# A change to a kernel

A Trainium2 kernel in Tile. Each change is traced through the code before it is run; then its result is given, and at the end why.

## The inputs

From the reference program:

~~~python
kernel_name = 'mk_conv_seq_d4_conv_nchw512_2cd87b'
~~~

The reference program's inputs, by name, type and shape:

~~~text
x: float32 [4, 512, 32, 32]
L0_conv_Wp: float32 [1536, 512]
L0_conv_bp: float32 [1536]
L0_conv_Wo: float32 [512, 512]
L0_conv_bo: float32 [512]
L1_conv_wq: float32 [64, 512]
L1_conv_bq: float32 [64]
L1_conv_wk: float32 [64, 512]
L1_conv_bk: float32 [64]
L1_conv_wv: float32 [512, 512]
L1_conv_bv: float32 [512]
L1_conv_gamma: float32 [1]
L2_conv_norm_w: float32 [512]
L2_conv_w_qkv: float32 [1536, 512]
L2_conv_b_qkv: float32 [1536]
L2_conv_w_proj: float32 [512, 512]
L2_conv_b_proj: float32 [512]
L3_conv_norm_w: float32 [512]
L3_conv_norm_b: float32 [512]
L3_conv_qkv_w: float32 [1536, 512]
L3_conv_qkv_b: float32 [1536]
L3_conv_proj_w: float32 [512, 512]
L3_conv_proj_b: float32 [512]
~~~

## The kernel

This version passes the check below. Parts that the changes do not touch are left out, as marked.

~~~python
import itertools
from contextlib import ExitStack, nullcontext
import numpy as np
import concourse.bacc as bacc
import concourse.bass as bass
import concourse.tile as tile
from concourse import mybir
from concourse._compat import with_exitstack
from concourse.bass_utils import run_bass_kernel_spmd
from concourse.masks import make_identity
F32 = mybir.dt.float32
AF = mybir.ActivationFunctionType
ALU = mybir.AluOpType
AX = mybir.AxisListType
P = 128
B = 4
C = 512
S = 1024
NC = C // P
NT = S // P
TB = 512
NTB = S // TB
QT = TB // P
M = 64
GROUP = 16
LIMIT = 1e18
COLS = [
# ... lines 28 to 37 left out
COL = {}
for _name, _n in COLS:
    COL[_name] = sum(n for _, n in COLS[: len(COL)])
NCOLS = sum(n for _, n in COLS)
@with_exitstack
def general_path(ctx: ExitStack, tc: tile.TileContext, d: dict, out: bass.AP):
    nc = tc.nc
    const = ctx.enter_context(tc.tile_pool(name="const", bufs=1))
    xpool = ctx.enter_context(tc.tile_pool(name="xpool", bufs=1))
    wpool = ctx.enter_context(tc.tile_pool(name="wpool", bufs=1))
    work = ctx.enter_context(tc.tile_pool(name="work", bufs=1))
    small = ctx.enter_context(tc.tile_pool(name="small", bufs=4))
    PSUM = bass.MemoryType.PSUM
    ps_acc = ctx.enter_context(tc.tile_pool(name="ps_acc", bufs=2, space=PSUM))
    ps_sc = ctx.enter_context(tc.tile_pool(name="ps_sc", bufs=2, space=PSUM))
    ps_tr = ctx.enter_context(tc.tile_pool(name="ps_tr", bufs=2, space=PSUM))
    def acc_tile():
        return ps_acc.tile([P, TB], F32, tag="acc", name="acc")
    def load_wqkv(src, split=False):
        t = wpool.tile([P, NC, 3 * C], F32, tag="wqkv", name="wqkv")
        v = src.rearrange("(c p) o -> p c o", p=P)
        if split:
            return t, v
        nc.sync.dma_start(t, v)
        return t
    def load_wo(src):
        t = wpool.tile([P, NC, C], F32, tag="wo", name="wo")
        nc.sync.dma_start(t, src.rearrange("(c p) o -> p c o", p=P))
        return t
    xs = [xpool.tile([P, NC, S], F32, tag=f"x{b}", name=f"x{b}") for b in range(B)]
    xin = d["x"].rearrange("b (c p) s -> b p c s", p=P)
    xout = out.rearrange("b (c p) s -> b p c s", p=P)
    cols = const.tile([P, NCOLS], F32, name="cols")
# ... lines 71 to 78 left out
    wqk1 = work.tile([P, NC, 2 * M], F32, tag="xn", bufs=2, name="wqk1")
    nc.sync.dma_start(wqk1, d["wqk1"].rearrange("(c p) o -> p c o", p=P))
    wv1 = work.tile([P, NC, C], F32, tag="xn", bufs=2, name="wv1")
    nc.sync.dma_start(wv1, d["wv1"].rearrange("(c p) o -> p c o", p=P))
    bq1 = const.tile([M, 1], F32, name="bq1")
    nc.sync.dma_start(bq1, d["bq1"])
    bk1 = const.tile([P, M], F32, name="bk1")
    nc.sync.dma_start(bk1, d["bk1"].partition_broadcast(P))
    gamma = const.tile([P, 1], F32, name="gamma")
    nc.sync.dma_start(gamma, d["gamma"].partition_broadcast(P))
    ident = const.tile([P, P], F32, name="ident")
    make_identity(nc, ident)
    ones = const.tile([P, P], F32, name="ones")
    nc.vector.memset(ones, 1.0)
    eps = const.tile([P, 1], F32, name="eps")
    nc.vector.memset(eps, 1e-5)
    gmat = const.tile([P, P // GROUP, GROUP], F32, name="gmat")
# ... lines 96 to 104 left out
    def col(name, c, p0=0, p1=P):
        return cols[p0:p1, COL[name] + c : COL[name] + c + 1]
    def project_qkv(wqkv, bias, scale, src):
        q = work.tile([P, NC, S], F32, tag="q", name="q")
        k = work.tile([P, NC, S], F32, tag="k", name="k")
        v = work.tile([P, NT, C], F32, tag="v", name="v")
        for tb in range(NTB):
# ... lines 112 to 139 left out
    def attention(b, q, k, v, heads, bias, wo, bo, hooks, last):
# ... lines 141 to 145 left out
        def head_rows(h):
            if hd >= P:
                return [h * nk + i for i in range(nk)], 0, P
            per = P // hd
            return [h // per], (h % per) * hd, (h % per + 1) * hd
        def scores(i):
            qb, h, t = items[i]
            chunks, p0, p1 = head_rows(h)
            ps = ps_sc.tile([P, S], F32, tag="sc", name="sc")
# ... lines 155 to 162 left out
            nmax = small.tile([P, 1], F32, tag="nmax", name="nmax")
            nc.vector.tensor_reduce(nmax, ps, AX.X, ALU.max, negate=True)
            pr = work.tile([P, S], F32, tag="pr", bufs=2, name="pr")
            rs = small.tile([P, 1], F32, tag="rs", name="rs")
            nc.scalar.activation(pr, ps, AF.Exp, bias=nmax, accum_out=rs)
            ri = small.tile([P, 1], F32, tag="ri", name="ri")
# ... lines 169 to 171 left out
        def transposes(i):
            qb, h, t = items[i]
            if t == 0:
                pts[qb, h] = [
                    work.tile([P, NT // 2, TB], F32, tag="pt", bufs=3, name="pt") for _ in range(2)
                ]
            pr = probs.pop(i)
            for half in range(2):
                ps = ps_tr.tile([P, NT // 2, P], F32, tag="tr", name="tr")
# ... lines 181 to 187 left out
        def values(qb, h):
            pt = pts.pop((qb, h))
            if h == 0:
                ots[qb] = work.tile([P, NC, TB], F32, tag="ot", name="ot")
# ... lines 192 to 220 left out
        while i < n + 2 or due:
# ... lines 222 to 234 left out
            i += 1
    def attention_layer(wqkv, wo, bias, bo, heads, norm=None, after_qkv=None, last=False):
        scale = float(C // heads) ** -0.5
        steps = NTB * heads * QT
        ready = {}
        def normed(b, tb):
            ready[b, tb] = norm(b, tb)
# ... lines 242 to 260 left out
    bv1 = work.tile([P, C], F32, tag="pr", bufs=2, name="bv1")
    nc.sync.dma_start(bv1, d["bv1"].partition_broadcast(P))
    def softplus(z, e, u, l):
        nc.vector.scalar_tensor_tensor(e, z, -1.0, z, ALU.mult, ALU.min)
        nc.scalar.activation(e, e, AF.Exp)
        nc.vector.tensor_scalar(u, e, 1.0, None, ALU.add)
        nc.scalar.activation(l, u, AF.Ln)
        nc.vector.scalar_tensor_tensor(u, u, 1.0, e, ALU.subtract, ALU.subtract)
        nc.vector.tensor_tensor(l, l, u, ALU.subtract)
        nc.vector.scalar_tensor_tensor(z, z, 0.0, l, ALU.max, ALU.add)
    def linear_attention(b):
        x = xs[b]
        qbuf = work.tile([P, NC, S], F32, tag="q", name="qbuf")
        qf = qbuf[:M, 0, :]
        for tb in range(NTB):
# ... lines 276 to 283 left out
        kbuf = work.tile([P, 4, NT, M], F32, tag="k", name="kbuf")
        kf = kbuf[:, 0]
        ps = acc_tile()
# ... lines 287 to 295 left out
        v = work.tile([P, NT, C], F32, tag="v", name="v1")
# ... lines 297 to 304 left out
        gate = small.tile([P, NC], F32, tag="gate", name="gate")
        gsum = small.tile([P, NC], F32, tag="gsum", name="gsum")
# ... lines 307 to 310 left out
        kv = work.tile([M, C], F32, tag="pt", bufs=3, name="kv")
        ps = acc_tile()
# ... lines 313 to 317 left out
        ksum = small.tile([M, M], F32, tag="ksum", bufs=2, name="ksum")
        ps = acc_tile()
# ... lines 320 to 324 left out
        for tb in range(NTB):
# ... lines 326 to 328 left out
            rd = work.tile([M, TB], F32, tag="pt", bufs=3, name="rd")
# ... lines 330 to 340 left out
    def layer_norm(b, tb):
        x = xs[b][:, :, bass.ts(tb, TB)]
        xn = work.tile([P, NC, TB], F32, tag="xn", bufs=2, name="ln")
        mean = acc_tile()
        for c in range(NC):
            nc.tensor.matmul(mean, lhsT=ones, rhs=x[:, c, :], start=(c == 0), stop=(c == NC - 1))
        for c in range(NC):
            nc.vector.scalar_tensor_tensor(
                xn[:, c, :], mean, -1.0 / C, x[:, c, :], ALU.mult, ALU.add
            )
        var = acc_tile()
        for c in range(NC):
            sq = work.tile([P, TB], F32, tag="sq", bufs=2, name="sq")
            nc.scalar.activation(sq, xn[:, c, :], AF.Square)
            nc.tensor.matmul(var, lhsT=ones, rhs=sq, start=(c == 0), stop=(c == NC - 1))
        rstd = work.tile([P, TB], F32, tag="sq", bufs=2, name="rstd")
        nc.scalar.activation(rstd, var, AF.Sqrt, bias=eps, scale=1.0 / C)
        nc.vector.reciprocal(rstd, rstd)
        for c in range(NC):
            nc.vector.scalar_tensor_tensor(
                xn[:, c, :], xn[:, c, :], col("nw2", c), rstd, ALU.mult, ALU.mult
            )
        return xn
# ... lines 364 to 369 left out
    def group_norm(b, tb):
        x = xs[b]
        if tb == 0:
            stats = small.tile([P, NC, NTB, nc.vector.BN_STATS_DIM], F32, tag="st", bufs=1, name="st")
            mv = small.tile([P, NC, 2], F32, tag="mv", bufs=1, name="mv")
# ... lines 375 to 383 left out
            gs = small.tile([P, NC, 2], F32, tag="gs", bufs=1, name="gs")
            nc.vector.tensor_copy(gs.rearrange("p c s -> p (c s)"), ps[:, : 2 * NC])
            gm, gv = gs[:, :, 0], gs[:, :, 1]
            dm = small.tile([P, NC], F32, tag="dm", bufs=1, name="dm")
# ... lines 388 to 391 left out
            a = small.tile([P, NC], F32, tag="ga", bufs=2, name="ga")
            sh = small.tile([P, NC], F32, tag="gb", bufs=2, name="gb")
            nc.vector.tensor_tensor(a, ps[:, :NC], gv, ALU.add)
            nc.scalar.activation(a, a, AF.Sqrt, bias=eps)
            nc.vector.reciprocal(a, a)
            nc.vector.tensor_tensor(a, a, cols[:, COL["nw3"] : COL["nw3"] + NC], ALU.mult)
            nc.vector.tensor_tensor(sh, gm, a, ALU.mult)
# ... lines 399 to 401 left out
        xn = work.tile([P, NC, TB], F32, tag="xn", bufs=2, name="gn")
# ... lines 403 to 411 left out
def plain_path(ctx: ExitStack, tc: tile.TileContext, d: dict, out: bass.AP, count):
    nc = tc.nc
    const = ctx.enter_context(tc.tile_pool(name="const", bufs=1))
    xpool = ctx.enter_context(tc.tile_pool(name="xpool", bufs=1))
    wpool = ctx.enter_context(tc.tile_pool(name="wpool", bufs=1))
    work = ctx.enter_context(tc.tile_pool(name="work", bufs=1))
    small = ctx.enter_context(tc.tile_pool(name="small", bufs=2))
    PSUM = bass.MemoryType.PSUM
    dram = ctx.enter_context(tc.tile_pool(name="dram", bufs=1, space=bass.MemoryType.DRAM))
    ps_acc = ctx.enter_context(tc.tile_pool(name="ps_acc", bufs=4, space=PSUM))
    ps_sc = ctx.enter_context(tc.tile_pool(name="ps_sc", bufs=2, space=PSUM))
    def acc_tile():
        return ps_acc.tile([P, TB], F32, tag="acc", name="acc")
    def two_tile(name):
        return ps_sc.tile([P, 2, TB], F32, tag="sc", name=name)
    def row_tile(name):
        return work.tile([P, TB], F32, tag="row", bufs=3, name=name)
    def pt_tile(name):
        return work.tile([P, 2, TB], F32, tag="pt", bufs=4, name=name)
    def sum_tile(name):
        return work.tile([P, 2, TB], F32, tag="sum", bufs=2, name=name)
    def many_tile(name):
        return work.tile([P, NC, TB], F32, tag="many", name=name)
    def v_tiles():
        return [work.tile([P, 2, C], F32, tag=f"v{i}", name=f"v{i}") for i in range(NT // 2)]
    def q_tiles():
        return [chunks_tile(f"q{tb}", f"q{tb}") for tb in range(NTB)]
    def chunks_tile(tag, name, bufs=1):
        return work.tile([P, NC, TB], F32, tag=tag, bufs=bufs, name=name)
    def load_wqkv(src):
        t = wpool.tile([P, NC, 3 * C], F32, tag="wqkv", name="wqkv")
        nc.sync.dma_start(t, src.rearrange("(c p) o -> p c o", p=P))
        return t
    def load_wo(src):
        t = wpool.tile([P, NC, C], F32, tag="wo", name="wo")
        nc.sync.dma_start(t, src.rearrange("(c p) o -> p c o", p=P))
        return t
    def load_bias(bv, wo, tiles, row=None):
        w = wo.rearrange("(c p) i -> p c i", p=P)
        if row is None:
            row = row_tile("bv")
        nc.sync.dma_start(row, bv.partition_broadcast(P))
        for i, t in enumerate(tiles):
            nc.sync.dma_start(t, w[:, 2 * i : 2 * i + 2, :])
        return row, tiles
    def weighted_bias(name, loaded):
        row, tiles = loaded
        bo = small.tile([P, NC], F32, tag=name, bufs=1, name=name)
        for c in range(NC):
            w = tiles[c // 2][:, c % 2, :]
            nc.vector.scalar_tensor_tensor(
                w, w, 1.0, row, ALU.mult, ALU.mult, accum_out=bo[:, c : c + 1]
            )
        if name in COL:
            nc.vector.tensor_tensor(bo, bo, cols[:, COL[name] : COL[name] + NC], ALU.add)
        return bo
    xs, homes = {}, {}
    def x_tile(b):
        xs[b] = xpool.tile([P, NC, S], F32, tag="x", bufs=2, name=f"x{b}")
        return xs[b]
    def away(b):
        homes[b] = dram.tile([P, NC, S], F32, tag=f"home{b}", bufs=1, name=f"home{b}")
        nc.sync.dma_start(homes[b], xs.pop(b))
    def back(b):
        nc.sync.dma_start(x_tile(b), homes.pop(b))
    xin = d["x"].rearrange("b (c p) s -> b p c s", p=P)
    xout = out.rearrange("b (c p) s -> b p c s", p=P)
    wqkv0 = wpool.tile([P, NC, 3 * C], F32, tag="wqkv", name="wqkv")
# ... lines 480 to 484 left out
    cols = const.tile([P, NCOLS], F32, name="cols")
# ... lines 486 to 494 left out
    block1 = chunks_tile("xn", "block1", 2)
    wqk1 = block1[:, 0, :].rearrange("p (c o) -> p c o", c=NC)
    nc.sync.dma_start(wqk1, d["wqk1"].rearrange("(c p) o -> p c o", p=P))
    feat = block1[:, 1:3, :].rearrange("p a s -> p (a s)")
    kv = block1[:, 3, :]
    bv1 = const.tile([P, C], F32, name="bv1")
    nc.sync.dma_start(bv1, d["bv1"].partition_broadcast(P))
    bqk1 = const.tile([P, 1], F32, name="bqk1")
    nc.sync.dma_start(bqk1, d["bqk1"])
    gamma = const.tile([P, 1], F32, name="gamma")
    nc.sync.dma_start(gamma, d["gamma"].partition_broadcast(P))
    ident = const.tile([P, P], F32, name="ident")
    make_identity(nc, ident)
    ones = const.tile([P, P], F32, name="ones")
    nc.vector.memset(ones, 1.0)
    eps = const.tile([P, 1], F32, name="eps")
    nc.vector.memset(eps, 1e-5)
    UNITS = B * NTB * (NC + 1 + NC)
    tops = const.tile([P, 2, UNITS], F32, name="tops")
    nc.vector.memset(tops, 0.0)
    unit = itertools.count()
    gmat = const.tile([P, P // GROUP, GROUP], F32, name="gmat")
    nc.vector.memset(gmat, 1.0 / GROUP)
# ... lines 518 to 525 left out
    def col(name, c, p0=0, p1=P):
        return cols[p0:p1, COL[name] + c : COL[name] + c + 1]
    def product(ps, lhs, rhs):
        for c in range(NC):
            nc.tensor.matmul(ps, lhsT=lhs(c), rhs=rhs(c), start=(c == 0), stop=(c == NC - 1))
# ... lines 531 to 533 left out
    def tick():
        for item in later:
            item[0] -= 1
        while later and later[0][0] <= 0:
            later.pop(0)[1]()
    def slot():
        tick()
        if pieces:
            pieces.pop(0)()
    idle = lambda: None
    soon = lambda: tc.high_priority(offset=300)
    def both(*fs):
        return lambda: [f() for f in fs]
    def flush():
        while later:
            later.pop(0)[1]()
        while pieces:
            pieces.pop(0)()
    def invert(rd, ps):
        nc.vector.reciprocal(rd, ps)
        n, m = next(unit), rd.shape[0]
        for i, t in enumerate((ps, rd)):
            closing[:] = [nc.vector.tensor_reduce(tops[:m, i, n : n + 1], t, AX.X, ALU.max).ins]
    def sum_inputs(tiles, inputs):
        t = tiles
        nc.vector.tensor_tensor(t[0], inputs(0, 1), inputs(0, 0), ALU.subtract)
        nc.vector.tensor_tensor(t[1], inputs(1, 1), t[0], ALU.subtract)
        nc.vector.tensor_tensor(t[2], inputs(1, 1), inputs(0, 1), ALU.subtract)
        last = nc.vector.tensor_tensor(t[3], inputs(1, 0), t[1], ALU.subtract)
        summed[:] = [last.ins]
        return t
    def sum_weights(s, w):
        nc.gpsimd.tensor_tensor(s[0], w(1, 0), w(1, 1), ALU.add)
        nc.gpsimd.tensor_tensor(s[1], s[0], w(0, 0), ALU.subtract)
        nc.gpsimd.tensor_tensor(s[2], w(0, 0), w(1, 0), ALU.subtract)
        nc.gpsimd.tensor_tensor(s[3], w(0, 1), s[1], ALU.subtract)
        return s
    def block_sums(w):
        s = sum_tile("ws").rearrange("p a (c m) -> p (a c) m", m=P)
        return sum_weights([s[:, 2 * i : 2 * i + 2, :] for i in range(4)], w)
    def tokens_moving(ps, w, x, m, o, start, stop):
        nc.tensor.matmul(
            ps, lhsT=w[:, m, :], rhs=x[:, m, :], start=start, stop=stop, skip_group_check=True
        )
    def seven_products(
        n, weights, inputs, bias, dst, sums, ws=None, matmul=tokens_moving, view=lambda ps: ps,
        slots=0, first=False, done=lambda tb, o: None,
    ):
        stt = nc.vector.scalar_tensor_tensor
        one, five, seven, made = {}, {}, {}, {}
        inner = lambda o: block_sums(lambda i, j: weights(i, j, o))
        def mult(o, ps, w, x, start=True, stop=True, ms=(0, 1)):
            for m in ms:
                matmul(ps, w, x, m, o, start and m == 0, stop and m == 1)
        def join(out, ps, i, o, other):
            with soon():
                if bias is None:
                    nc.vector.tensor_tensor(out, view(ps), other, ALU.add)
                else:
                    joined[:] = [stt(out, view(ps), bias(i, o), other, ALU.add, ALU.add).ins]
        def p1(o, ms=(0, 1)):
            if 0 in ms:
                one[o] = acc_tile()
            mult(o, one[o], weights(0, 0, o), inputs(0, 0), stop=False, ms=ms)
            if 1 in ms:
                nc.scalar.copy(dst(0, 1, o), view(one[o]))
        def p2(o, ms=(0, 1)):
            mult(o, one[o], weights(0, 1, o), inputs(1, 0), start=False, ms=ms)
            if 1 in ms and bias is None:
                nc.scalar.copy(dst(0, 0, o), view(one.pop(o)))
            elif 1 in ms:
                nc.scalar.activation(dst(0, 0, o), one.pop(o), AF.Identity, bias=bias(0, o))
        def p3(o):
            mult(o, five[o], made[o][3], inputs(1, 1), start=False)
            join(dst(0, 1, o), five.pop(o), 0, o, dst(0, 1, o))
            done(1, o)
        def p4(o):
            mult(o, seven[o], weights(1, 1, o), t[3], start=False)
            join(dst(1, 0, o), seven.pop(o), 1, o, dst(0, 1, o))
            done(0, o)
        def p5(o):
            five[o] = acc_tile()
            mult(o, five[o], made[o][0], t[0], stop=False)
            join(dst(1, 1, o), five[o], 1, o, dst(1, 1, o))
        def p6(o):
            ps = acc_tile()
            mult(o, ps, made[o][1], t[1])
            with soon():
                nc.vector.tensor_tensor(dst(0, 1, o), dst(0, 1, o), view(ps), ALU.add)
        def p7(o):
            seven[o] = acc_tile()
            mult(o, seven[o], made[o][2], t[2], stop=False)
            with soon():
                nc.vector.tensor_tensor(dst(1, 1, o), dst(0, 1, o), view(seven[o]), ALU.add)
# ... lines 628 to 667 left out
    def weights_moving(ps, w, x, m, o, start, stop):
        for r in range(2):
            nc.tensor.matmul(
                ps[:, bass.ts(r, C // 2)], lhsT=x[:, m, bass.ts(2 * o + r, P)], rhs=w[:, m, :],
                start=(start and r == 0), stop=stop, skip_group_check=True,
            )
    def keys_first(ps, w, x, m, o, start, stop):
        nc.tensor.matmul(
            ps, lhsT=x[:, m, bass.ts(o, P)], rhs=w[:, m, :], start=start, stop=stop,
            skip_group_check=True,
        )
# ... lines 679 to 694 left out
    def project_qkv(wqkv, bias, src, vt, room, first=False, between=lambda: None):
        q = q_tiles()
        k = work.tile([P, NC, S], F32, tag="k", name="k")
        inputs = lambda j, tb: src(tb)[:, 2 * j : 2 * j + 2, :]
        made = []
        def sums():
            with tc.issue_after(closing.pop()) if closing else nullcontext():
                made.extend(sum_inputs([pt_tile("t") for _ in range(4)], inputs))
            return made
# ... lines 704 to 718 left out
    def output_sums(wo):
        t = work.tile([P, 4, NC // 2, C // 2], F32, tag="os", bufs=1, name="os")
        return sum_weights(
            [t[:, i] for i in range(4)],
            lambda i, j: wo[:, 2 * j : 2 * j + 2, i * C // 2 : (i + 1) * C // 2],
        )
    def attention(b, q, key, v, heads, scale, wo, os, bo, hooks={}, last=False, end=None, plain=False):
# ... lines 726 to 733 left out
        half = lambda i: slice(i * P // 2, (i + 1) * P // 2)
# ... lines 735 to 771 left out
                        parts_of[qb] = many_tile("sums")
# ... lines 773 to 820 left out
            rds[qb, g] = row_tile("rd")
            invert(rds[qb, g], ps)
        def sum_shared(us):
# ... lines 824 to 833 left out
            rd = row_tile("rd")
            invert(rd[:m], ps[:m])
            spread = work.tile([P, NC, TB], F32, tag="rds", name="rds")
            home = dram.tile(
# ... lines 838 to 849 left out
        def normalise_shared(us):
            with tc.issue_after(summed[0] if us[-1] == steps[-1][:2] else adds[-1]):
                for u in us:
                    normalise(*u)
        def normalise(qb, g):
            rd = rds.pop((qb, g))
            o = ots[qb][:, g, :]
            source = outs.pop((qb, g))[0] if (qb, g) in outs else o
            nc.vector.tensor_tensor(o, source, rd, ALU.mult)
            xv = x[:, g, bass.ts(qb, TB)]
            with tc.issue_after(exps[-1]):
                nc.scalar.activation(xv, xv, AF.Identity, bias=bo[:, g : g + 1])
        def finish(qb, o, ps):
            xv = x[:, o, bass.ts(qb, TB)]
            nc.vector.tensor_tensor(xv, ps, xv, ALU.add)
            if last:
                nc.sync.dma_start(xout[b, :, o, bass.ts(qb, TB)], xv)
        def project_out(qb):
# ... lines 868 to 873 left out
            two = work.tile([P, 2, TB], F32, tag="ou", bufs=1, name="ou")
            d, e = (view(two[:, i, :]) for i in range(2))
            t = work.tile([P, 3, 2, n], F32, tag="oi", bufs=1, name="oi")
            t = [t[:, i] for i in range(3)] + [inputs(0, 1)]
            ps = {}
            def mult(i, w, t, start=True, stop=True):
                if start:
                    ps[i] = acc_tile()
                for m, o in itertools.product(range(2), range(2)):
                    nc.tensor.matmul(
                        ps[i][:, bass.ts(o, n)], lhsT=w[:, m, bass.ts(o, P)], rhs=t[:, m, :],
                        start=(start and m + o == 0), stop=(stop and m == 1), skip_group_check=True,
                    )
            def add(i, out, *others):
                for a in (view(ps[i]), *others):
                    nc.vector.tensor_tensor(out, out, a, ALU.add)
            def finish(i, tb, *args):
                add(*args)
                if last:
                    nc.sync.dma_start(
                        xout[b, :, 2 * i : 2 * i + 2, qb * TB + tb * n : qb * TB + (tb + 1) * n],
                        xv(i, tb),
                    )
# ... lines 897 to 899 left out
            def second():
                mult(1, w(0, 1), inputs(1, 0), start=False)
                finish(0, 0, 1, xv(0, 0))
                mult(6, os[1], t[1])
                add(6, d)
            def third():
                mult(7, os[2], t[2], stop=False)
                nc.vector.tensor_tensor(e, d, view(ps[7]), ALU.add)
                mult(5, os[0], t[0], stop=False)
                finish(1, 1, 5, xv(1, 1), e)
            def fourth():
                mult(7, w(1, 1), t[3], start=False)
                finish(1, 0, 7, xv(1, 0), d)
                mult(5, os[3], inputs(1, 1), start=False)
                finish(0, 1, 5, xv(0, 1), d)
            return second, third, fourth
        def project_out_plain(qb):
            ot = ots.pop(qb)
            for a in range(0, NC, 2):
                two = {o: acc_tile() for o in (a, a + 1)}
                for cs in (range(NC - 1), (NC - 1,)):
                    for o, c in itertools.product(two, cs):
                        nc.tensor.matmul(
                            two[o], lhsT=wo[:, c, bass.ts(o, P)], rhs=ot[:, c, :],
                            start=(c == 0), stop=(c == NC - 1),
                        )
                for o, ps in two.items():
                    finish(qb, o, ps)
# ... lines 928 to 944 left out
        per = 2 if pair else 1
        parts = []
        for m in range(0, len(steps) + 2, per):
# ... lines 948 to 950 left out
            for n in range(m, m + per):
                if n >= 2:
# ... lines 953 to 972 left out
                    elif final and not pair and not us:
                        normalise(qb, g)
                    if n - 2 == len(steps) - 1 and end is not None:
                        flush()
                        end_program(qb)
# ... lines 978 to 996 left out
    def one_head(b, q, ws, acc, xn, sums, v, scale, bias, room, between, parts):
        x = xs[b]
        wide = wpool.tile([P, NC, C], F32, tag="wo", name="pts")
# ... lines 1000 to 1004 left out
        def exp(tb, o):
            pt = pts[tb * NC + o]
            nc.scalar.activation(pt, pt, AF.Exp, scale=scale)
            taken.append(pt)
            if len(taken) > 1:
                nc.vector.tensor_tensor(acc, acc if len(taken) > 2 else taken[0], pt, ALU.add)
        seven_products(
            NC,
            lambda i, j, o: q[i][:, 2 * j : 2 * j + 2, :],
            lambda j, tb: xn[tb][:, 2 * j : 2 * j + 2, :],
            None,
            lambda i, tb, o: pts[tb * NC + o][:, i, :],
            lambda: sums,
# ... lines 1018 to 1021 left out
        def row_sums():
            rows = two_tile("rowsum")
            for t in range(NTB):
                nc.tensor.matmul(
                    rows[:, t, :], lhsT=ones, rhs=acc[:, t, :], start=True, stop=True
                )
            return rows
        def add_block(m, tb, t, source, quotient):
            nc.vector.tensor_tensor(t, source, quotient, ALU.mult)
            xv = x[:, m, bass.ts(tb, TB)]
            nc.vector.scalar_tensor_tensor(xv, t, bias[:, m : m + 1], xv, ALU.add, ALU.add)
        flush()
        between()
        if parts:
            rds = chunks_tile("q0", "rd")
            for k, (qb, m) in enumerate(itertools.product(range(NTB), range(NC))):
                if parts:
                    parts.pop(0)()
                out = acc_tile()
                for i, j in enumerate(order):
                    nc.tensor.matmul(
                        out, lhsT=v[j // 2][:, j % 2, bass.ts(m, P)], rhs=pts[j][:, qb, :],
                        start=(i == 0), stop=(i == NT - 1),
                    )
                if k == 0:
# ... lines 1047 to 1056 left out
        ws = [quarter(t) for t in (xn[1][:, 2:4, :], room[1][:, :2, :], room[1][:, 2:4, :])]
        ts = [chunks_tile("q0", "ts"), room[0], None, chunks_tile("q1", "ts")]
        weights = lambda i, j: [v[2 * j + m // 2][:, m % 2, i * n : (i + 1) * n] for m in range(4)]
        inputs = lambda j, tb: [pts[4 * j + m][:, tb, :] for m in range(4)]
# ... lines 1061 to 1065 left out
        ps = {}
        def each(out, a, b, op):
            for args in zip(out, a, b):
                nc.vector.tensor_tensor(*args, op)
        def mult(i, o, w, t, start=True, stop=True):
            if start:
                ps[i, o] = acc_tile()
            for m in range(4):
                nc.tensor.matmul(
                    ps[i, o], lhsT=w[m][:, bass.ts(o, P)], rhs=t[m],
                    start=(start and m == 0), stop=(stop and m == 3), skip_group_check=True,
                )
        def finish(i, tb, o, t, source):
            add_block(2 * i + o, tb, t, source, quotients[tb])
        def add(out, a, b):
            with soon():
                nc.vector.tensor_tensor(out, a, b, ALU.add)
        def p1(o):
            mult(1, o, weights(0, 0), inputs(0, 0), stop=False)
            nc.scalar.copy(d[o], ps[1, o])
        def p2(o):
            mult(1, o, weights(0, 1), inputs(1, 0), start=False)
        def p3(o):
            mult(5, o, s4, inputs(1, 1), start=False)
            add(d[o], d[o], ps[5, o])
            finish(0, 1, o, d[o], d[o])
        def p4(o):
            mult(7, o, weights(1, 1), t4, start=False)
            add(e[o], d[o], ps[7, o])
            finish(1, 0, o, e[o], e[o])
        def p5(o):
            mult(5, o, s1, t1, stop=False)
            add(e[o], e[o], ps[5, o])
            finish(1, 1, o, e[o], e[o])
        def p6(o):
            mult(6, o, s2, t2)
            add(d[o], d[o], ps[6, o])
        def p7(o):
            mult(7, o, s3, t3, stop=False)
            add(e[o], d[o], ps[7, o])
        p1(0)
        p1(1)
        each(s1, weights(1, 0), weights(1, 1), ALU.add)
        each(s2, s1, weights(0, 0), ALU.subtract)
        each(t1, inputs(0, 1), inputs(0, 0), ALU.subtract)
        each(t2, inputs(1, 1), t1, ALU.subtract)
        p2(0)
        p2(1)
# ... lines 1114 to 1116 left out
        for o in range(2):
            finish(0, 0, o, e[o], ps[1, o])
        each(s3, weights(0, 0), weights(1, 0), ALU.subtract)
        each(t3, inputs(1, 1), inputs(0, 1), ALU.subtract)
        each(t4, inputs(1, 0), t2, ALU.subtract)
        each(s4, weights(0, 1), s2, ALU.subtract)
        for f, o in [
            (p6, 0), (p7, 0), (p6, 1), (p5, 0), (p4, 0), (p7, 1), (p3, 0), (p5, 1), (p4, 1), (p3, 1)
        ]:
            f(o)
    def softplus(z, e, u, l):
        nc.vector.scalar_tensor_tensor(e, z, -1.0, z, ALU.mult, ALU.min)
        nc.scalar.activation(e, e, AF.Exp)
        nc.vector.tensor_scalar(u, e, 1.0, None, ALU.add)
        nc.scalar.activation(l, u, AF.Ln)
        nc.vector.scalar_tensor_tensor(u, u, 1.0, e, ALU.subtract, ALU.subtract)
        nc.vector.tensor_tensor(l, l, u, ALU.subtract)
        nc.vector.scalar_tensor_tensor(z, z, 0.0, l, ALU.max, ALU.add)
    def linear_attention(b, scratch):
        x = xs[b]
        t = {}
        flat = lambda tile: tile.rearrange("p a s -> p (a s)")
        def features(tb):
            if tb == 0:
                t["ps"] = two_tile("feat")
            product(
                t["ps"][:, tb, :], lambda c: wqk1[:, c, :], lambda c: x[:, c, bass.ts(tb, TB)]
            )
            if tb == NTB - 1:
                nc.scalar.activation(feat, flat(t.pop("ps")), AF.Identity, bias=bqk1)
                softplus(feat, *(flat(scratch(i)) for i in range(3)))
        def gates():
            gate = t["gate"] = small.tile([P, NC], F32, tag="gate", name="gate")
            gsum = small.tile([P, NC], F32, tag="gsum", name="gsum")
            nc.vector.tensor_reduce(gate, x, AX.X, ALU.max)
            for c in range(NC):
                copy = flat(scratch(3))
                nc.scalar.activation(copy, x[:, c, :], AF.Identity, accum_out=gsum[:, c : c + 1])
            nc.vector.scalar_tensor_tensor(gate, gsum, 1.0 / S, gate, ALU.mult, ALU.add)
            nc.vector.tensor_scalar(gate, gate, gamma, None, ALU.mult)
        def transpose_x(i):
            ps = two_tile("xt")
            for s in range(2):
                for c in range(NC):
                    nc.tensor.transpose(
                        ps[:, s, bass.ts(c, P)], x[:, c, bass.ts(2 * i + s, P)], ident
                    )
            t["xt", i] = scratch((i + 3) % 4)
            if i % 2:
                nc.vector.tensor_copy(t["xt", i], ps)
            else:
                nc.scalar.copy(t["xt", i], ps)
        def transpose_keys():
            ps = two_tile("keys")[:, 0, :]
            for j in range(NT):
                nc.tensor.transpose(ps[:, bass.ts(j, M)], feat[M:, bass.ts(j, P)], ident[M:, M:])
            kf = row_tile("kf")
            nc.scalar.copy(kf, ps)
            t["kf"] = kf.rearrange("p (t m) -> p t m", m=M)
            part = t["part"] = small.tile([P, 2, M], F32, tag="kpart", bufs=1, name="kpart")
            nc.vector.tensor_reduce(
                part[:, 0, :], kf.rearrange("p (t m) -> p m t", m=M), AX.X, ALU.add
            )
            nc.vector.tensor_copy(part[:, 1, :], part[:, 0, :])
        def keys_times_x(i):
            if i == 0:
                t["kx"] = acc_tile()
            xt = t.pop(("xt", i))
            for s in range(2):
                nc.tensor.matmul(
                    t["kx"][s * M : (s + 1) * M, :], lhsT=t["kf"][:, 2 * i + s, :],
                    rhs=xt[:, s, :], start=(i == 0), stop=(i == NT // 2 - 1),
                )
            if i == NT // 2 - 1:
                kx = row_tile("kx")
                nc.scalar.copy(kx, t["kx"])
                t["kx"] = kx
        def sum_keys():
            ps = two_tile("ksum")[:, 0, :M]
            nc.tensor.matmul(
                ps, lhsT=t["part"].rearrange("p a m -> p (a m)"), rhs=ones[:, :M],
                start=True, stop=True,
            )
            t["ksum"] = small.tile([M, M], F32, tag="ksum", name="ksum")
            nc.vector.tensor_scalar(t["ksum"], ps[:M], 1e-6, None, ALU.add)
            t["kcol"] = small.tile([P, 1], F32, tag="kcol", name="kcol")
            nc.vector.tensor_copy(t["kcol"], ps[:, :1])
        def divide_queries():
            ps = two_tile("denom")
            for tb in range(NTB):
                nc.tensor.matmul(
                    ps[:M, tb, :], lhsT=t["ksum"], rhs=feat[:M, bass.ts(tb, TB)],
                    start=True, stop=True,
                )
            t["denom"] = ps
            divide(0)
        def divide(tb):
            qv = feat[:M, bass.ts(tb, TB)]
            rd = row_tile("rdq")[:M, :]
            nc.vector.reciprocal(rd, t["denom"][:M, tb, :])
            nc.vector.tensor_tensor(qv, qv, rd, ALU.mult)
            if tb == NTB - 1:
                nc.sync.dma_start(feat[M:, :], feat[:M, :])
        def transpose_kx():
            ps = two_tile("kxt")[:, 0, :]
            for c in range(NC):
                nc.tensor.transpose(ps[:, bass.ts(c, P)], t["kx"][:, bass.ts(c, P)], ident)
            halves = row_tile("kxh")
            nc.scalar.copy(halves, ps)
            h = halves.rearrange("p (c a m) -> p c a m", c=NC, m=M)
            kxt = t["kxt"] = row_tile("kxt").rearrange("p (c a m) -> p c a m", c=NC, m=M)
            for a in range(2):
                nc.vector.tensor_tensor(
                    kxt[:, :, a, :], h[:, :, 0, :], h[:, :, 1, :], ALU.add
                )
        def keys_times_values():
            ps = two_tile("kv")[:, 0, :]
            product(
                ps, lambda c: t["kxt"][:, c].rearrange("p a m -> p (a m)"), lambda c: wv1[:, c, :]
            )
            nc.vector.scalar_tensor_tensor(kv, bv1, t["kcol"], ps, ALU.mult, ALU.add)
        def update(tb):
            ps = [two_tile("upd") for _ in range(NC // 2)]
            for o in range(NC):
                h = slice(o % 2 * M, (o % 2 + 1) * M)
                nc.tensor.matmul(
                    ps[o // 2][:, o % 2, :], lhsT=kv[h, bass.ts(o, P)],
                    rhs=feat[h, bass.ts(tb, TB)], start=True, stop=True,
                )
            for o in range(NC):
                xv = x[:, o, bass.ts(tb, TB)]
                nc.vector.scalar_tensor_tensor(
                    xv, ps[o // 2][:, o % 2, :], t["gate"][:, o : o + 1], xv, ALU.mult, ALU.add
                )
        return [
            gates,
# ... lines 1253 to 1260 left out
            both(lambda: keys_times_x(2), lambda: keys_times_x(3), sum_keys),
            divide_queries,
            transpose_kx,
            lambda: divide(1),
            keys_times_values,
            idle,
            *[lambda tb=tb: update(tb) for tb in range(NTB)],
        ]
    def layer_norm(b, tb, tiles):
        x = lambda c: xs[b][:, c, bass.ts(tb, TB)]
        t = {}
        def add():
            s = t["s"] = row_tile("s")
            nc.vector.tensor_tensor(s, x(0), x(1), ALU.add)
            for c in range(2, NC):
                nc.vector.tensor_tensor(s, s, x(c), ALU.add)
        def center():
            xn = tiles[tb]
            t["ps"] = two_tile("lnsums")
            mean = t["ps"][:, 0, :]
            nc.tensor.matmul(mean, lhsT=ones, rhs=t["s"], start=True, stop=True)
            for c in range(NC):
                nc.vector.scalar_tensor_tensor(
                    xn[:, c, :], mean, -1.0 / C, x(c), ALU.mult, ALU.add
                )
            for c in range(NC):
                sq = row_tile("sq")
                nc.scalar.activation(sq, xn[:, c, :], AF.Square)
                if c == 0:
                    t["sq"] = sq
                else:
                    nc.vector.tensor_tensor(t["sq"], t["sq"], sq, ALU.add)
        def spread():
            xn = tiles[tb]
            var = t["ps"][:, 1, :]
            nc.tensor.matmul(var, lhsT=ones, rhs=t["sq"], start=True, stop=True)
            rstd = t["rstd"] = row_tile("rstd")
            nc.scalar.activation(rstd, var, AF.Sqrt, bias=eps, scale=1.0 / C)
            nc.vector.reciprocal(rstd, rstd)
        def scale():
            xn, rstd = tiles[tb], t["rstd"]
            for c in range(NC):
                nc.vector.scalar_tensor_tensor(
                    xn[:, c, :], xn[:, c, :], col("nw2", c), rstd, ALU.mult, ALU.mult
                )
        return [add, center, spread, scale]
    affine = {}
    def group_norm(b, tb, xn):
        x = xs[b]
        if tb == 0:
            stats = small.tile([P, NC, NTB, nc.vector.BN_STATS_DIM], F32, tag="st", bufs=1, name="st")
            mv = small.tile([P, NC, 2], F32, tag="mv", bufs=1, name="mv")
# ... lines 1313 to 1318 left out
        def means():
            ps = two_tile("gmean")[:, 0, : 2 * NC]
            nc.tensor.matmul(
                ps, lhsT=g, rhs=mv.rearrange("p c s -> p (c s)"), start=True, stop=True
            )
            gs = t["gs"] = small.tile([P, NC, 2], F32, tag="gs", bufs=1, name="gs")
            nc.vector.tensor_copy(gs.rearrange("p c s -> p (c s)"), ps)
            dm = t["dm"] = small.tile([P, NC], F32, tag="dm", bufs=1, name="dm")
            nc.vector.tensor_tensor(dm, mv[:, :, 0], gs[:, :, 0], ALU.subtract)
            nc.vector.tensor_tensor(dm, dm, dm, ALU.mult)
        def variances():
            gm, gv = t["gs"][:, :, 0], t["gs"][:, :, 1]
            ps = two_tile("gvar")[:, 0, :NC]
            nc.tensor.matmul(ps, lhsT=g, rhs=t["dm"], start=True, stop=True)
            a = small.tile([P, NC], F32, tag="ga", name="ga")
            sh = small.tile([P, NC], F32, tag="gb", name="gb")
            nc.vector.tensor_tensor(a, ps, gv, ALU.add)
            nc.scalar.activation(a, a, AF.Sqrt, bias=eps)
            nc.vector.reciprocal(a, a)
            nc.vector.tensor_tensor(a, a, cols[:, COL["nw3"] : COL["nw3"] + NC], ALU.mult)
            nc.vector.tensor_tensor(sh, gm, a, ALU.mult)
            nc.vector.tensor_tensor(sh, cols[:, COL["nb3"] : COL["nb3"] + NC], sh, ALU.subtract)
            affine[b] = a, sh
        def scale():
            a, sh = affine[b]
            for c in range(NC):
                nc.vector.tensor_scalar(
                    xn[:, c, :], x[:, c, bass.ts(tb, TB)], a[:, c : c + 1], sh[:, c : c + 1],
                    ALU.mult, ALU.add,
                )
        return [means, idle, variances, idle, scale] if tb == 0 else [scale]
    def verdict():
        assert next(unit) <= UNITS
        ok = const.tile([P, 2 * UNITS], F32, name="ok")
        nc.vector.tensor_scalar(ok, tops.rearrange("p a n -> p (a n)"), LIMIT, None, ALU.is_le)
        row = const.tile([P, 1], F32, name="row")
        nc.vector.tensor_reduce(row, ok, AX.X, ALU.min)
        ps = acc_tile()
        nc.tensor.matmul(ps[:1, :1], lhsT=row, rhs=ones[:, :1], start=True, stop=True)
        nc.vector.tensor_copy(count, ps[:1, :1])
    with tc.manual_schedule(engines={mybir.EngineType.PE}):
        bo0 = []
        def outputs_bias():
            if not bo0:
                with tc.issue_after(joined.pop()):
                    bo0.append(weighted_bias("bo0", loaded0))
        for b in range(B):
# ... lines 1366 to 1382 left out
            if b == B - 1:
                w2 = wpool.tile([P, 3 * NC, C], F32, tag="wqkv", name="w2")
# ... lines 1385 to 1389 left out
        def normed_tiles(b):
            if b % 2 == 0:
                t = work.tile([P, NTB, NC, TB], F32, tag="k", name="ln")
                return [t[:, tb, :, :] for tb in range(NTB)]
            return [chunks_tile("xn", "ln", 2) for _ in range(NTB)]
        def fold(ps, left, right, o):
            product(ps, lambda c: w2[:, left + c, bass.ts(o, P)], lambda c: right[:, c, :])
        wk = w2[:, NC : 2 * NC, :]
        two = two_tile("g")
        gps = {o: two[:, o, :] for o in range(2)}
        for o in gps:
# ... lines 1401 to 1418 left out
        for o in range(NC):
            ps = gps.get(o)
            if ps is None:
                ps = acc_tile()
                fold(ps, 0, wk, o)
            nc.scalar.copy(gq[:, o, :], ps)
            if o not in gps:
                slot()
        hv = w2[:, :NC, :]
        for o in range(NC):
            ps = acc_tile()
            fold(ps, 2 * NC, wo2, o)
            nc.scalar.copy(hv[:, o, :], ps)
            slot()
        with tc.issue_after(closing.pop()):
# ... lines 1434 to 1438 left out
        for b in range(B):
# ... lines 1440 to 1442 left out
            def sums():
                if b == 0:
                    made.extend(sum_inputs(spare, normed(xn)))
                return made
# ... lines 1447 to 1457 left out
            halves = work.tile([P, 2, 2, TB], F32, tag="os", name="qs")
            third = work.tile([P, 2, TB], F32, tag="oi", name="qs")
# ... lines 1460 to 1485 left out
            project_v(vt, hv, normed(xn), made, wpool.tile([P, NC, C], F32, tag="wo", name="ws"))
            one_head(
                b, q, places, work.tile([P, 2, TB], F32, tag="ou", name="acc"), xn, made, vt,
# ... lines 1489 to 1499 left out
        def group_normed(b, tb, ready):
            ready[tb] = chunks_tile("xn", "gn", 2)
            return group_norm(b, tb, ready[tb])
# ... lines 1503 to 1505 left out
        for b in range(B):
            vt = v_tiles()
            q, k = project_qkv(
                wqkv3, "bqkv3", lambda tb: ready[tb], vt,
                lambda: wpool.tile([P, NC, C], F32, tag="wo", name="ws") if b == 0
# ... lines 1511 to 1531 left out
def conv_seq(ctx: ExitStack, tc: tile.TileContext, d: dict, out: bass.AP):
    nc = tc.nc
    flag = ctx.enter_context(tc.tile_pool(name="flag", bufs=1))
    count = flag.tile([1, 1], mybir.dt.int32, name="count")
    plain_path(tc, d, out, count)
    good = nc.values_load(count, min_val=0, max_val=P)
    with tc.If(good < P):
        general_path(tc, d, out)
def kernel(**inputs):
# ... lines 1541 to 1582 left out
    d = {
        n: nc.dram_tensor(f"in_{n}", a.shape, mybir.dt.from_np(a.dtype), kind="ExternalInput").ap()
        for n, a in arrays.items()
    }
    out = nc.dram_tensor("out_0", (B, C, S), F32, kind="ExternalOutput").ap()
# ... lines 1588 to 1592 left out
~~~

## The check

Each version is built for the chip and then run in the instruction-level simulator with its race detector on. The run must end, and the outputs must be finite and agree with the reference within bounds. A version can fail by a data race, a semaphore race, a deadlock, NaN or inf, wrong values, a read of memory that it has not written, or a refusal by the build. The simulator fills memory that was never written with NaN and refuses most reads of bytes that still belong to an earlier tile. Tile gives a tile its slot at its first write; tiles of one tag take their slots in the order in which the code first writes them, while other ready work may be reordered; a deadlock over slots is found when the kernel is built.

## Change 1, to the kernel above

~~~diff
--- before.py
+++ after.py
@@ -499,8 +499,12 @@
     kv = block1[:, 3, :]
     bv1 = const.tile([P, C], F32, name="bv1")
     nc.sync.dma_start(bv1, d["bv1"].partition_broadcast(P))
-    bqk1 = const.tile([P, 1], F32, name="bqk1")
-    nc.sync.dma_start(bqk1, d["bqk1"])
+    bqk1 = const.tile([P, NTB], F32, name="bqk1")
+    nc.sync.dma_start(bqk1[:, 0:1], d["bqk1"])
+    for h in range(2):
+        nc.sync.dma_start(
+            bqk1[h * M : (h + 1) * M, 1:2], d["bqk1"][(1 - h) * M : (2 - h) * M]
+        )
     gamma = const.tile([P, 1], F32, name="gamma")
     nc.sync.dma_start(gamma, d["gamma"].partition_broadcast(P))
     ident = const.tile([P, P], F32, name="ident")
@@ -1136,15 +1140,23 @@
         x = xs[b]
         t = {}
         flat = lambda tile: tile.rearrange("p a s -> p (a s)")
+        half = lambda h: slice(h * M, (h + 1) * M)
         def features(tb):
             if tb == 0:
                 t["ps"] = two_tile("feat")
-            product(
-                t["ps"][:, tb, :], lambda c: wqk1[:, c, :], lambda c: x[:, c, bass.ts(tb, TB)]
-            )
-            if tb == NTB - 1:
-                nc.scalar.activation(feat, flat(t.pop("ps")), AF.Identity, bias=bqk1)
-                softplus(feat, *(flat(scratch(i)) for i in range(3)))
+                product(t["ps"][:, 0, :], lambda c: wqk1[:, c, :], lambda c: x[:, c, :TB])
+                return
+            ps = t.pop("ps")
+            for c, h in itertools.product(range(NC), range(2)):
+                nc.tensor.matmul(
+                    ps[half(h), 1, :], lhsT=wqk1[:, c, half(1 - h)], rhs=x[:, c, TB:],
+                    start=(c == 0), stop=(c == NC - 1),
+                )
+            for i in range(NTB):
+                nc.scalar.activation(
+                    feat[:, bass.ts(i, TB)], ps[:, i, :], AF.Identity, bias=bqk1[:, i : i + 1]
+                )
+            softplus(feat, *(flat(scratch(i)) for i in range(3)))
         def gates():
             gate = t["gate"] = small.tile([P, NC], F32, tag="gate", name="gate")
             gsum = small.tile([P, NC], F32, tag="gsum", name="gsum")
@@ -1169,7 +1181,8 @@
         def transpose_keys():
             ps = two_tile("keys")[:, 0, :]
             for j in range(NT):
-                nc.tensor.transpose(ps[:, bass.ts(j, M)], feat[M:, bass.ts(j, P)], ident[M:, M:])
+                h = half(1 - j * NTB // NT)
+                nc.tensor.transpose(ps[:, bass.ts(j, M)], feat[h, bass.ts(j, P)], ident[h, h])
             kf = row_tile("kf")
             nc.scalar.copy(kf, ps)
             t["kf"] = kf.rearrange("p (t m) -> p t m", m=M)
@@ -1197,26 +1210,22 @@
                 ps, lhsT=t["part"].rearrange("p a m -> p (a m)"), rhs=ones[:, :M],
                 start=True, stop=True,
             )
-            t["ksum"] = small.tile([M, M], F32, tag="ksum", name="ksum")
-            nc.vector.tensor_scalar(t["ksum"], ps[:M], 1e-6, None, ALU.add)
+            t["ksum"] = small.tile([P, M], F32, tag="ksum", name="ksum")
+            nc.vector.tensor_scalar(t["ksum"], ps, 1e-6, None, ALU.add)
             t["kcol"] = small.tile([P, 1], F32, tag="kcol", name="kcol")
             nc.vector.tensor_copy(t["kcol"], ps[:, :1])
         def divide_queries():
-            ps = two_tile("denom")
+            ps = two_tile("denom")[:, 0, :]
             for tb in range(NTB):
                 nc.tensor.matmul(
-                    ps[:M, tb, :], lhsT=t["ksum"], rhs=feat[:M, bass.ts(tb, TB)],
-                    start=True, stop=True,
-                )
-            t["denom"] = ps
-            divide(0)
-        def divide(tb):
-            qv = feat[:M, bass.ts(tb, TB)]
-            rd = row_tile("rdq")[:M, :]
-            nc.vector.reciprocal(rd, t["denom"][:M, tb, :])
-            nc.vector.tensor_tensor(qv, qv, rd, ALU.mult)
-            if tb == NTB - 1:
-                nc.sync.dma_start(feat[M:, :], feat[:M, :])
+                    ps[half(tb), :], lhsT=t["ksum"][half(tb)],
+                    rhs=feat[half(tb), bass.ts(tb, TB)], start=True, stop=True,
+                )
+            rd = row_tile("rdq")
+            nc.vector.reciprocal(rd, ps)
+            for tb in range(NTB):
+                qv = feat[half(tb), bass.ts(tb, TB)]
+                nc.vector.tensor_tensor(qv, qv, rd[half(tb)], ALU.mult)
         def transpose_kx():
             ps = two_tile("kxt")[:, 0, :]
             for c in range(NC):
@@ -1235,18 +1244,17 @@
                 ps, lambda c: t["kxt"][:, c].rearrange("p a m -> p (a m)"), lambda c: wv1[:, c, :]
             )
             nc.vector.scalar_tensor_tensor(kv, bv1, t["kcol"], ps, ALU.mult, ALU.add)
-        def update(tb):
-            ps = [two_tile("upd") for _ in range(NC // 2)]
-            for o in range(NC):
-                h = slice(o % 2 * M, (o % 2 + 1) * M)
-                nc.tensor.matmul(
-                    ps[o // 2][:, o % 2, :], lhsT=kv[h, bass.ts(o, P)],
-                    rhs=feat[h, bass.ts(tb, TB)], start=True, stop=True,
-                )
-            for o in range(NC):
-                xv = x[:, o, bass.ts(tb, TB)]
+        def update(a):
+            for o in (2 * a, 2 * a + 1):
+                ps = two_tile("upd")
+                for tb in range(NTB):
+                    nc.tensor.matmul(
+                        ps[:, tb, :], lhsT=kv[half(tb), bass.ts(o, P)],
+                        rhs=feat[half(tb), bass.ts(tb, TB)], start=True, stop=True,
+                    )
+                xv = x[:, o, :]
                 nc.vector.scalar_tensor_tensor(
-                    xv, ps[o // 2][:, o % 2, :], t["gate"][:, o : o + 1], xv, ALU.mult, ALU.add
+                    xv, flat(ps), t["gate"][:, o : o + 1], xv, ALU.mult, ALU.add
                 )
         return [
             gates,
@@ -1261,10 +1269,9 @@
             both(lambda: keys_times_x(2), lambda: keys_times_x(3), sum_keys),
             divide_queries,
             transpose_kx,
-            lambda: divide(1),
             keys_times_values,
             idle,
-            *[lambda tb=tb: update(tb) for tb in range(NTB)],
+            *[lambda a=a: update(a) for a in range(NC // 2)],
         ]
     def layer_norm(b, tb, tiles):
         x = lambda c: xs[b][:, c, bass.ts(tb, TB)]
~~~

### Trace

1. The hunks, in order.
- `bqk1` becomes `[P, 2]`: column 0 as before, column 1 with the 64-row halves swapped, by two more DMAs.
- `features`: `tb == 0` fills `ps[:, 0, :]` as before; `tb == 1` fills `ps[half(h), 1, :]` from `wqk1[:, c, half(1 - h)]`; one activation per block.
- `transpose_keys`: source rows become `half(1 - j * NTB // NT)`; output stays `ps[:, ts(j, M)]` of one bank.
- `ksum` becomes `[P, M]`.
- `divide_queries`: both matmuls write `two_tile("denom")[:, 0, :]` at `half(tb)`; `divide` and the DMA `feat[M:] <- feat[:M]` are removed.
- `update(a)`: one `two_tile` per `o`, bank `tb` per token block.
- The piece list loses `divide(1)`.

2. Bias. Column 0 is written whole. For h=0, rows 0:64 of column 1 come from `d["bqk1"][64:128]`; for h=1, rows 64:128 come from `[0:64]`. All 256 elements are written before the activations read them. The old load filled a `[P, 1]` tile, so each row is a single element and the slices fit. The shape of `d["bqk1"]` is set in `kernel`, which is left out.

3. Layout after `features`. The old code uses `feat[:M]` as queries and `feat[M:]` as keys, so `wqk1` columns 0:64 are q and 64:128 are k. Block 0: q on partitions 0:64, k on 64:128. Block 1: h=0 takes `half(1)`, so k sits on 0:64; h=1 takes `half(0)`, so q sits on 64:128. Bias column 1 is (k, q), which matches. Queries of block tb lie on `half(tb)` and keys on `half(1 - tb)`.

4. Two groups interleaved in bank 1 of "feat": does the second `start` clear the first group's bits? The order is (c0,h0,start), (c0,h1,start), (c1,h0), … (c3,h1,stop). The Trainium skill, PSUM — Partial Sum Buffer, states that the first matmul of a group clears the bits of its bank only on the quadrants it writes. h=0 writes quadrants 0-1 and h=1 quadrants 2-3, so the sums are independent. Both read operands from partitions 0:128, so these are column tiles of the same rows. The printed `keys_times_x` has this shape, `t["kx"][s * M : (s + 1) * M, :]` with `start=(i == 0)` and no `skip_group_check`, and the quadrant rule is what closes the point. The activations read a full `[128, 512]` bank each, all written.

5. `transpose_keys` by hand. `j * NTB // NT` is `(2j)//8`. For j=0..3 it is 0, so h=`half(1)`, rows 64:128, token columns 0:512. For j=4..7 it is 1, so h=`half(0)`, rows 0:64, columns 512:1024. These are the key rows of step 3, so the indices are right. `ident[h, h]` is a 64×64 identity starting on the same partition as `feat[h]`.

6. The same loop, destination side. Each transpose writes `ps[:, 64j : 64j+64]` on partitions 0:128; `[:, 0, :]` is 512 fp32, one 2 KiB bank. Before the change all eight read from partition 64, one row tile. Now j=3 reads from partition 64 and j=4 from partition 0. The Trainium skill, TensorE: Matmul & The Clock Gate, states that a transpose is a matmul, that the row tile follows the operands' start partition, and that matmuls on different row groups run concurrently, starting a few ns apart, though they start and end in program order. So j=3 (row tile 64, columns 192:256) and j=4 (row tile 0, columns 256:320) can write the same bank and all four quadrants together.

7. Does anything order j=3 before j=4? Both write the single tile `ps`. Tile serialises same-bank pairs of two different engines, while two TensorE writes get queue order only, which does not suffice across row tiles. The columns are disjoint, and the inputs `feat` and `ident` are ready before j=0, so no data dependency puts a wait on j=4. The two are adjacent in the loop with no instruction between. The Trainium skill, PSUM — Partial Sum Buffer, states that different row tiles may not write one bank at once, that software has to synchronise them, and that such a pair of one tiling mode on one bank × quadrant raises the collision error. No printed line supplies that wait. This is a PSUM bank conflict in the first call of `linear_attention`.

8. `sum_keys`. `lhsT` is `part` flattened to `[128, 128]`, with `part[:, 1]` a copy of `part[:, 0]`, so `ps` `[128, 64]` holds the key sums twice, rows 0:64 and 64:128. The new `ksum` reads all 128 rows, all written by that matmul; one PSUM input, fp32 SBUF output.

9. `divide_queries`. tb=0: operands on 0:64, output partitions 0:64, tile (0, 0). tb=1: operands on 64:128, output 64:128, tile (64, 64). Both are in bank 0 of "denom" and come from different row tiles, back to back. The output quadrants differ (0-1 against 2-3). The measured error is per bank × quadrant, while the vendor's wording forbids different row tiles on the same bank outright, so this is a second possible conflict, weaker than step 7. The old code gave each tb its own bank on one row tile. `reciprocal(rd, ps)` reads 128 rows, all written. In `tensor_tensor(qv, qv, rd[half(tb)])` both SBUF inputs start on the same partition, 0 or 64.

10. Removed DMA. It copied normalised queries onto rows 64:128 for the old `update`. The new `update` reads only `feat[half(tb), ts(tb)]`, which `divide_queries` writes in place. Nothing reads the missing copy, and the wait it carried on the key transposes has no overwrite left to guard.

11. `update(a)`. a=0 gives o=0,1 and a=1 gives o=2,3. `kv` is doubled over both halves, since `kxt[:, :, a, :]` is written for a=0,1 and `kcol` has 128 rows. tb=0 writes bank 0 from row tile 0 and tb=1 bank 1 from row tile 64, separate banks. `flat(ps)` is `[128, 1024]`, matching `x[:, o, :]`; `features` already read a two-bank operand. Tag "sc" has two slots and each tile is released by its own vector op, so at most two are live. "denom" is now freed sooner, which eases slot pressure. The placing of the pieces is left out.

12. Forecast. Indices, biases and values trace correctly, and no unwritten read appears. The fault met first is the pair j=3, j=4 in `transpose_keys`: two row tiles writing one bank on the same quadrants with queue order only, present on every schedule that keeps them adjacent. The "denom" pair comes later and is less sure. A pass remains possible if the detector tolerates these pairs or another instruction separates them. The run is expected to stop on a PSUM bank conflict.

Verdict before the run: it fails with a data race (chance of passing: 30 in 100).

### Result

The version failed with a data race.

~~~text
PsumBankConflict: PSUM bank conflict (core 0): PE WRITE(keys_1505) and the earlier PE WRITE(keys_1505) both use PSUM bank 4, partitions 0-31, and nothing orders them: the earlier instruction is PE instruction #776 and engine PE is only synchronized with PE instructions through #758. PSUM collision: two Tensor Engine matmuls from different row tiles (stationary operands at SBUF partitions 64 and 0, tiling mode 64x128) write the same PSUM bank quadrant (partitions 0-127 and 0-127) without ordering. The PE array runs different row tiles of one tiling mode concurrently; on trn2 this is NRT error 1004 (PSUM_COLLISION) at 4 or more fp32 columns per matmul and silently wrong sums at 1-2 columns.
Prior Instruction I-1509 :  PE Matmult out=[dt.float32@keys_1505_set+192:[[1024, 128], [1, 64]]] in=[dt.float32@ident_121_set+8256:[[128, 64], [1, 64]], dt.float32@block1_111_set+131968:[[2048, 64], [1, 128]]] start_tensor_calc=True stop_tensor_calc=True is_transpose=True tile_size=(64, 128) tile_position=(64, 0) 
Current Instruction I-1510 :  PE Matmult out=[dt.float32@keys_1505_set+256:[[1024, 128], [1, 64]]] in=[dt.float32@ident_121_set:[[128, 64], [1, 64]], dt.float32@block1_111_set+1024:[[2048, 64], [1, 128]]] start_tensor_calc=True stop_tensor_calc=True is_transpose=True tile_size=(64, 128) tile_position=(0, 0) 
~~~

## Trying a fix

Steps 6 and 7 found it: keys_1505+192 is j=3 from partition 64, +256 is j=4 from partition 0, both in bank 4 with queue order only. Each row tile needs its own bank. Step 9's "denom" pair gets the same cure, as its row tiles share a bank.

~~~diff
--- before.py
+++ after.py
@@ -1180,10 +1180,15 @@
                 nc.scalar.copy(t["xt", i], ps)
         def transpose_keys():
-            ps = two_tile("keys")[:, 0, :]
+            ps = two_tile("keys")
             for j in range(NT):
-                h = half(1 - j * NTB // NT)
-                nc.tensor.transpose(ps[:, bass.ts(j, M)], feat[h, bass.ts(j, P)], ident[h, h])
+                tb = j * NTB // NT
+                h = half(1 - tb)
+                nc.tensor.transpose(
+                    ps[:, tb, bass.ts(j % (NT // NTB), M)], feat[h, bass.ts(j, P)], ident[h, h]
+                )
             kf = row_tile("kf")
-            nc.scalar.copy(kf, ps)
+            nc.scalar.copy(
+                kf.rearrange("p (a s) -> p a s", a=NTB), ps[:, :, : NT // NTB * M]
+            )
             t["kf"] = kf.rearrange("p (t m) -> p t m", m=M)
             part = t["part"] = small.tile([P, 2, M], F32, tag="kpart", bufs=1, name="kpart")
@@ -1216,13 +1221,13 @@
             nc.vector.tensor_copy(t["kcol"], ps[:, :1])
         def divide_queries():
-            ps = two_tile("denom")[:, 0, :]
+            ps = two_tile("denom")
             for tb in range(NTB):
                 nc.tensor.matmul(
-                    ps[half(tb), :], lhsT=t["ksum"][half(tb)],
+                    ps[half(tb), tb, :], lhsT=t["ksum"][half(tb)],
                     rhs=feat[half(tb), bass.ts(tb, TB)], start=True, stop=True,
                 )
             rd = row_tile("rdq")
-            nc.vector.reciprocal(rd, ps)
             for tb in range(NTB):
+                nc.vector.reciprocal(rd[half(tb)], ps[half(tb), tb, :])
                 qv = feat[half(tb), bass.ts(tb, TB)]
                 nc.vector.tensor_tensor(qv, qv, rd[half(tb)], ALU.mult)
~~~

Transposes j=0..3 write bank 0 and j=4..7 bank 1 of a tile that already owned both, so no space is added. The copy reads 2 x 256 written columns into the 512 of kf in the old order. Each "denom" bank now has one row tile, and its two reciprocals read only written halves. What remains is a second fault hidden by the first, in the halved features or in the shortened list of pieces. Chance of passing: 85 in 100.

The patched version passed the check.

The pass confirms that separate banks end the "keys" conflict; the patched version was not run on a chip. It cures the fault without a wait. "Each row tile needs its own bank" is too strong: the message faults the pair "without ordering", so a wait would also do. The "denom" hunk was not tested alone, so its need is not proven; it gives up the change's single `nc.vector.reciprocal(rd, ps)` for two half-height ones.

## Why change 1 failed

The rule is in the message and in the PSUM skill page that step 7 cites: different row tiles of one tiling mode run concurrently and may not write one bank quadrant unless software orders them. Disjoint columns do not help. The original loop was safe because `feat[M:, ...]` kept all eight transposes on one row tile.

A run on a chip would be harmed too: at 64 fp32 columns, both sources give error 1004 (not run).

The trace in hindsight. The forecast was right, and by the real cause: steps 6 and 7 decided it and hold. The doubt in step 12 is settled: the detector does not tolerate the pair, and nothing separated the two transposes. The interleaved groups of step 4 stay in the patched version, so the checker accepts them. As for the `denom` pair of step 9, the first run stopped before it, and the patched version gives each row tile its own bank. The vendor wording in that skill page forbids the pair per bank, the message per bank quadrant. Step 2 rested on the left-out shape of `d["bqk1"]`, and step 11 on the left-out placing of pieces.

To carry over. When a change makes a loop of matmuls or PE transposes read operands from different start partitions, list each instruction's row tile, PSUM bank and output quadrants. Two row tiles of one tiling mode writing the same bank and quadrant need separate banks or quadrants, a single row tile, or something that orders them, such as a wait or an explicit drain, even at disjoint columns.
